# A change to a kernel

A Trainium2 kernel in raw Bass. Each change is traced through the code before it is run; then its result is given, and at the end why.

## The inputs

From the reference program:

~~~python
kernel_name = 'mk_gnn_preln_d1_gnn_r8_1a4c0d'
_drawn_inputs = setup_inputs
def setup_inputs(seed: int=0):
    np.random.seed(seed)
    _w = jnp.asarray
    def _rec_inputs():
        import jax
        import jax.numpy as jnp
        _gk = jax.random.key(seed)
        x = -0.0005121 + 1.001 * jax.random.normal(jax.random.fold_in(_gk, 1), (6250, 64), jnp.float32)
        _s = jax.random.randint(jax.random.fold_in(_gk, 2), (100000,), 0, 6250, jnp.int32)
        _d = jax.random.randint(jax.random.fold_in(_gk, 3), (100000,), 0, 6250, jnp.int32)
        _loop = jnp.arange(6250, dtype=jnp.int32)
        src = jnp.concatenate([_s, _d, _loop])
        dst = jnp.concatenate([_d, _s, _loop])
        _o = jnp.argsort(dst, stable=True)
        src = src[_o]
        dst = dst[_o]
        edge_attr_64 = -8.16379e-05 + 0.999858 * jax.random.normal(jax.random.fold_in(_gk, 12), (206250, 64), jnp.float32)
        return (x, src, dst, edge_attr_64)
    x, src, dst, edge_attr_64 = _rec_inputs()
    def _L0_gnn_setup():
        import jax, jax.numpy as jnp
        import numpy as np
        N_NODES = 6250
        N_EDGES = 200000
        HID = 64
        key = jax.random.key(seed)
        ks = jax.random.split(key, 8)
        node_feat = jax.random.normal(ks[0], (N_NODES, HID), dtype=jnp.float32)
        edge_feat = jax.random.normal(ks[1], (N_EDGES, HID), dtype=jnp.float32)
        src = jax.random.randint(ks[2], (N_EDGES,), 0, N_NODES, dtype=jnp.int32)
        dst = jax.random.randint(ks[3], (N_EDGES,), 0, N_NODES, dtype=jnp.int32)
        s1 = 1.0 / np.sqrt(HID)
        s2 = 1.0 / np.sqrt(2 * HID)
        W1 = jax.random.uniform(ks[4], (HID, 2 * HID), jnp.float32, -s1, s1)
        b1 = jax.random.uniform(ks[5], (2 * HID,), jnp.float32, -s1, s1)
        W2 = jax.random.uniform(ks[6], (2 * HID, HID), jnp.float32, -s2, s2)
        b2 = jax.random.uniform(ks[7], (HID,), jnp.float32, -s2, s2)
        return {'node_feat': node_feat, 'edge_feat': edge_feat, 'src': src, 'dst': dst, 'W1': W1, 'b1': b1, 'W2': W2, 'b2': b2}
    _L0_gnn_all = _L0_gnn_setup()
    _L0_gnn_in = {k: v for k, v in _L0_gnn_all.items() if k in ('W1', 'b1', 'W2', 'b2')}
    del _L0_gnn_all
    return {'x': x, 'src': src, 'dst': dst, 'edge_attr_64': edge_attr_64, 'L0_gnn_W1': _L0_gnn_in['W1'], 'L0_gnn_b1': _L0_gnn_in['b1'], 'L0_gnn_W2': _L0_gnn_in['W2'], 'L0_gnn_b2': _L0_gnn_in['b2']}
def setup_inputs(seed=0):
    import zlib
    import numpy as np
    out = dict(_drawn_inputs(seed))
    spreads = {}
    factors = {'L0_gnn_b1': 7.07, 'L0_gnn_b2': 3.761}
    for name, (base, spread) in spreads.items():
        noise = np.random.default_rng([zlib.crc32(name.encode()), seed]).standard_normal(out[name].shape)
        drawn = base * np.exp(spread * noise) if base else spread * noise
        out[name] = jnp.asarray(drawn.astype(out[name].dtype))
    for name, factor in factors.items():
        out[name] = (out[name] * factor).astype(out[name].dtype)
    return out
~~~

## The kernel

This version passes the check below. Parts that the changes do not touch are left out, as marked.

~~~python
import numpy as np
import concourse.bass as bass
from concourse import mybir
from contextlib import ExitStack
def build_gnn_layer(nc, x, src, dst, edge, w1, b1, w2, b2, out):
    f32, i32, bf16 = mybir.dt.float32, mybir.dt.int32, mybir.dt.bfloat16
    ALU = mybir.AluOpType
    ACT = mybir.ActivationFunctionType
    AX = mybir.AxisListType
    P = 128
    N, F = x.shape
    E = dst.shape[0]
    HID = w1.shape[1]
    EPS = 1e-5
    NT = -(-N // P)
    NLAST = N - (NT - 1) * P
    SLOTS = 64
    LAST = NT // 2
    DTS = LAST + 1
    HALF = 56
    assert NT % 2 == 1 and 2 * HALF >= NLAST and HALF % 8 == 0
    ROWP, STEP = 125, 66
    PER = E // ROWP
# ... lines 24 to 29 stand in the diff
    SLOT_EDGES = 4
    TILES_E = CK * KK
    BATCH = 32
    HI = 50
# ... lines 34 to 48 left out
    def share(number, first, last, turn):
        if not first <= turn <= last:
            return range(0)
# ... lines 52 to 57 stand in the diff
        def sb(name, shape, dt=f32):
            return ctx.enter_context(nc.sbuf_tensor(name, shape, dt))
        def ps(name, shape, dt=f32):
            return ctx.enter_context(nc.psum_tensor(name, shape, dt))
        def sem(name):
            return ctx.enter_context(nc.semaphore(name))
        x_sb = sb("x_sb", [P, NT, F])
        h_sb = sb("h_sb", [P, NT, F])
        h_parts = sb("h_parts", [P, NT, 3, F], bf16)
        counts = [sb(f"counts{b}", [P, NT, 2 * P], bf16) for b in range(2)]
        arena = [counts[b][:, :, :].rearrange("p s q -> p (s q)") for b in range(2)]
        edges = [sb(f"edges{b}", [P, CK, KK * F]) for b in range(SLOT_EDGES)]
# ... lines 70 to 92 stand in the diff
        shift_f = sb("shift_f", [P, 1])
        cnt = [sb(f"cnt{b}", [P, 2]) for b in range(2)]
        node_f = sb("node_f", [P, NT + 1])
        g2 = [sb(f"g2_{b}", [P, 2, STEP], i32) for b in range(2)]
        below = [sb(f"below{b}", [P, 2, STEP], bf16) for b in range(2)]
        ell_idx = [sb(f"ell_idx{b}", [P, 2], i32) for b in range(2)]
# ... lines 99 to 107 left out
        pad_sb = sb("pad_sb", [SLOTS, 2])
        low_row = sb("low_row", [P, 2, CK])
        win_tab = sb("win_tab", [P, 2, CK, W])
        iota_lo = sb("iota_lo", [P, P], bf16)
# ... lines 112 to 116 left out
        ones_b = sb("ones_b", [P, P], bf16)
# ... lines 118 to 122 left out
        var = sb("var", [P, NT])
        std = sb("std", [P, NT])
        rstd = sb("rstd", [P, NT])
        eps_col = sb("eps_col", [P, 1])
        w1_sb = sb("w1_sb", [2 * F, HID])
        w2_sb = sb("w2_sb", [HID, F])
        b1_col = sb("b1_col", [HID, 1])
        b2_all = sb("b2_all", [P, F])
# ... lines 131 to 138 stand in the diff
        flag_f = sb("flag_f", [1, 1])
        flag_i = sb("flag_i", [1, 1], i32)
        g_dst = sb("g_dst", [P, 1], i32)
# ... lines 142 to 154 left out
        row_ps = turn_ps[:, 208:208 + NT]
        shift_ps = turn_ps[:, 260:261]
# ... lines 157 to 172 stand in the diff
        shifted, shift_made = sem("shifted"), sem("shift_made")
        idx_made, r0_set, r0_made = sem("idx_made"), sem("r0_set"), sem("r0_made")
        ell_in = [sem("ell_in0"), sem("ell_in1")]
        matched, turned, codes_made = sem("matched"), sem("turned"), sem("codes_made")
        hots_made, counted, copied = sem("hots_made"), sem("counted"), sem("copied")
        dst_rows_in = [sem("dst_rows_in0"), sem("dst_rows_in1")]
        rel_made, rel_turned, rel_copied, e_hots = sem("rel_made"), sem("rel_turned"), sem("rel_copied"), sem("e_hots")
        edges_in = [sem(f"edges_in{b}") for b in range(SLOT_EDGES)]
        edges_done, sums_done = sem("edges_done"), sem("sums_done")
        agg_copied, hid_made, relu_made = sem("agg_copied"), sem("hid_made"), sem("relu_made")
        rows_made, rows_added = sem("rows_made"), sem("rows_added")
        rows_out = [sem("rows_out0"), sem("rows_out1")]
        far_found, worst_made, worst_turned, flag_made = (
            sem("far_found"), sem("worst_made"), sem("worst_turned"), sem("flag_made"))
        def bc(ap, shape):
            return ap.to_broadcast(shape)
# ... lines 189 to 203 stand in the diff
                    sp.dma_start(x_sb[:, lo:full, :],
                                 x[lo * P:full * P, :].rearrange("(t p) f -> p t f", p=P)).then_inc(x_in[s], 16)
                    if hi == NT:
# ... lines 207 to 221 stand in the diff
                    for c in range(0, CK, CK // 2):
                        sp.dma_start(edges[t % SLOT_EDGES][:, c:c + CK // 2, :],
                                     edge[bass.ds(first + c * CHUNK, RANGE // 2), :].rearrange(
# ... lines 225 to 229 left out
                def store_rows(f):
                    sp.wait_ge(rows_added, f + 1)
                    if f < LAST:
                        sp.dma_start(out[2 * f * P:(2 * f + 2) * P, :].rearrange("(h p) f -> p h f", p=P),
# ... lines 234 to 240 stand in the diff
                        _, firsts = nc.values_load_multi_w_load_instructions(
                            r0_i[0:1, 2 * j:2 * j + 2], engines=[mybir.EngineType.SP], min_val=0, max_val=E - RANGE,
                            skip_runtime_bounds_check_because="held to the last range of edges")
                    else:
                        firsts = [E - RANGE]
                    if j >= 2:
# ... lines 247 to 255 stand in the diff
                        store_rows(j - 2)
                store_rows(DTS - 2)
                store_rows(DTS - 1)
                sp.wait_ge(h_out, 16)
                sp.wait_ge(rows_out[0], 16 * (LAST // 2 + 1))
# ... lines 261 to 286 stand in the diff
                        act.wait_ge(hots_made, 4 * (j - 1))
                    nc.scalar.copy(codes[j % 2][:, :, :, :],
                                   bc(codes_ps.rearrange("p (c i o) -> p c i o", c=2, o=1), [P, 2, P, 2])
# ... lines 290 to 297 left out
                def copy_agg(f):
# ... lines 299 to 302 left out
                    cols = 2 * P if f < LAST else 2 * HALF
                    nc.scalar.copy(agg_sb[:, 0:cols], sum_ps[f % 2][:, 0:cols]).then_inc(agg_copied, 1)
                def relu(f):
                    act.wait_ge(hid_made, f + 1)
                    act.wait_ge(w_in, 80)
                    if f >= 1:
                        act.wait_ge(rows_made, f)
                    cols = 2 * P if f < LAST else 2 * HALF
                    nc.scalar.activation(hid_sb[:, 0:cols], hid_ps[:, 0:cols], ACT.Relu,
                                         bias=b1_col[:, 0:1]).then_inc(relu_made, 1)
                def copy_counts(j, u):
                    g = step_index(j, u)
                    act.wait_ge(counted, g + 1)
                    half = P if j < LAST else HALF
                    nc.scalar.copy(
# ... lines 318 to 335 stand in the diff
                            take_codes(j + 1)
                relu(DTS - 2)
# ... lines 338 to 340 left out
            def _(pool):
                steps = [0]
                def chain(instruction):
                    steps[0] += 1
                    instruction.then_inc(pool_step, 1)
                    pool.wait_ge(pool_step, steps[0])
# ... lines 347 to 367 left out
                def edge_tables():
                    last_shift = float(NLAST - (31 * 4 + 16))
                    nc.gpsimd.tensor_scalar(tile_base[:, :], iota_p[0:2 * CK, :], float(CK), None, ALU.is_ge)
                    nc.gpsimd.tensor_scalar(low_row[:, 0, :], low_raw[:, 0:CK], 0.0, float(P - W), ALU.max, ALU.min)
                    chain(nc.gpsimd.tensor_scalar(low_row[:, 1, :], low_raw[:, 0:CK], last_shift, 0.0, ALU.add, ALU.max))
                    nc.gpsimd.tensor_scalar(tile_base[:, :], tile_base[:, :], float(P), None, ALU.mult)
                    chain(nc.gpsimd.tensor_scalar(low_row[:, 1, :], low_row[:, 1, :], float(P - W), None, ALU.min))
                    for v in range(2):
                        last = nc.gpsimd.tensor_tensor(
                            win_tab[:, v, :, :],
                            bc(iota_w[:, :].rearrange("p (o w) -> p o w", o=1), [P, CK, W]),
                            bc(low_row[:, v, :].rearrange("p (c o) -> p c o", o=1), [P, CK, W]), ALU.add)
                    chain(last)
                    pool.sem_inc(const_made, 1)
                def gather_rows(j):
                    if j >= 2:
                        pool.wait_ge(below_made, j - 1)
                    for h in range(tiles_in(j)):
                        t = 2 * j + h
                        nc.gpsimd.indirect_dma_start(
                            out=g2[j % 2][:, h, :], out_offset=None, in_=dst.rearrange("(r e) -> r e", e=STEP),
# ... lines 389 to 394 stand in the diff
                    for h in range(n):
                        last = nc.gpsimd.tensor_scalar(below[j % 2][:, h, :], g2[j % 2][:, h, :],
                                                       node_f[:, 2 * j + h:2 * j + h + 1], None, ALU.is_lt)
                    last.then_inc(below_made, 1)
                def place_ranges(j):
                    n = tiles_in(j)
                    if j >= 2:
                        pool.wait_ge(ell_in[j % 2], 32 * (j // 2))
                    pool.wait_ge(rp_made, j + 1)
# ... lines 404 to 410 stand in the diff
                    else:
                        pool.wait_ge(shift_made, 1)
                        nc.gpsimd.tensor_copy(ell_idx[j % 2][0:HALF, 1:2], shift_f[0:HALF, :]).then_inc(idx_made, 1)
                def gather_slots(j):
                    pool.wait_ge(idx_made, j + 1 + (j == LAST))
                    if j >= 2:
                        pool.wait_ge(turned, j - 1)
                    for h in range(2):
# ... lines 419 to 425 stand in the diff
                    n = tiles_in(j)
                    pool.wait_ge(dst_rows_in[j % 2], 32 * (j // 2) + 16 * n)
                    if j >= 2:
                        pool.wait_ge(rel_turned, j - 1)
# ... lines 430 to 458 stand in the diff
                                                ALU.add).then_inc(bias_added, 1)
                make_rel(DTS - 1)
            @block.vector
            def _(dve):
                steps = [0]
                def chain(instruction):
                    steps[0] += 1
                    instruction.then_inc(dve_step, 1)
                    dve.wait_ge(dve_step, steps[0])
# ... lines 468 to 470 left out
                def subtract_mean(s):
                    at = slice(CUTS[s], CUTS[s + 1])
                    dve.wait_ge(x_in[s], 16 * x_slice_dmas(s))
                    chain(nc.vector.tensor_reduce(mean[:, at], x_sb[:, at, :], AX.X, ALU.add))
                    chain(nc.vector.tensor_scalar(mean[:, at], mean[:, at], 1.0 / F, None, ALU.mult))
                    nc.vector.tensor_tensor(h_sb[:, at, :], x_sb[:, at, :], per_node(mean, s),
                                            ALU.subtract).then_inc(mean_sub, 1)
                def variance(s):
                    at = slice(CUTS[s], CUTS[s + 1])
                    dve.wait_ge(squared, s + 1)
                    nc.vector.tensor_reduce(var[:, at], sq_sb[:, at, :], AX.X, ALU.add).then_inc(var_made, 1)
                def normalize():
                    dve.wait_ge(std_made, 1)
                    chain(nc.vector.reciprocal(rstd[:, :], std[:, :]))
                    for s in range(SLICES):
                        part = h_sb[:, CUTS[s]:CUTS[s + 1], :]
                        nc.vector.scalar_tensor_tensor(out=part, in0=part, scalar=0.0, in1=per_node(rstd, s),
                                                       op0=ALU.max, op1=ALU.mult).then_inc(h_made, 1)
                def find_rows():
                    dve.wait_ge(dst_in, 48)
# ... lines 491 to 520 stand in the diff
                    n = tiles_in(j)
# ... lines 522 to 524 left out
                def match(j):
                    dve.wait_ge(ell_in[j % 2], 32 * (j // 2 + 1))
                    if j >= 2:
                        dve.wait_ge(turned, j - 1)
                    words = ell[j % 2][:, :, :, :].rearrange("p h s w -> p (h s w)")
                    nodes, his = words.bitcast(f32)[:, 1::2], words.bitcast(bf16)[:, 1::4]
                    for h in range(2):
                        at = slice(h * SLOTS, (h + 1) * SLOTS)
                        col = 2 * j + h
                        last = nc.vector.scalar_tensor_tensor(out=hi_m[j % 2][:, at], in0=nodes[:, at],
                                                              scalar=node_f[:, col:col + 1], in1=his[:, at],
                                                              op0=ALU.not_equal, op1=ALU.add)
                    last.then_inc(matched, 1)
                def hots(j, b):
                    n = 4 * j + b
                    pairs = batch_pairs(j, b)
                    first = b * BATCH
                    dve.wait_ge(codes_made, j + 1)
                    if n >= 2:
                        dve.wait_ge(counted, batch_end(n - 2) + 1)
                    def one(out_ap, table_ap, which, width):
                        return nc.vector.tensor_tensor(
                            out_ap.rearrange("p i (a t) -> p i a t", t=2),
                            bc(table_ap.rearrange("p (o a t) -> p o a t", o=1, t=2), [P, pairs, width // 2, 2]),
                            bc(codes[j % 2][:, which, first:first + pairs, :].rearrange("p i (o t) -> p i o t", o=1),
                               [P, pairs, width // 2, 2]), ALU.is_equal)
                    one(lo_hot[n % 2][:, 0:pairs, :], iota_lo[:, :], 0, P)
                    one(hi_hot[n % 2][:, 0:pairs, :], iota_hi[:, :], 1, HI).then_inc(hots_made, 1)
                def edge_hots(m, h):
# ... lines 554 to 557 left out
                    nc.vector.tensor_tensor(
# ... lines 559 to 561 left out
                        ALU.is_equal).then_inc(e_hots, 1)
                def add_rows(f):
# ... lines 564 to 569 left out
                    nc.vector.tensor_tensor(o_sb[f % 2][:, 0:n, :],
                                            out_ps[:, 0:n * F].rearrange("p (h f) -> p h f", f=F),
                                            x_sb[:, 2 * f:2 * f + n, :], ALU.add).then_inc(rows_added, 1)
# ... lines 573 to 578 stand in the diff
                        last = nc.vector.tensor_scalar(far_c[:, v, 1, :], low_row[:, v, :], iota_p[:, 0:1], None, ALU.is_le)
                    chain(last)
                    chain(nc.vector.tensor_reduce(far_t[:, 1:5], far_c[:, :, :, :], AX.X, ALU.add))
                    nc.vector.tensor_scalar(far_t[:, 1:5:2], far_t[:, 1:5:2], -float(CHUNK), None, ALU.mult)
                    chain(nc.vector.tensor_scalar(far_t[:, 2:5:2], far_t[:, 2:5:2], float(CHUNK), None, ALU.mult))
# ... lines 584 to 597 stand in the diff
                def make_flag():
                    dve.wait_ge(worst_turned, 1)
                    chain(nc.vector.tensor_reduce(flag_f[:, :], worst_ps[0:1, :], AX.X, ALU.max))
                    chain(nc.vector.tensor_scalar(flag_f[:, :], flag_f[:, :], 0.0, 1.0, ALU.max, ALU.min))
                    nc.vector.tensor_copy(flag_i[:, :], flag_f[:, :]).then_inc(flag_made, 1)
# ... lines 603 to 624 stand in the diff
                            edge_hots(j - 1, 1)
                        if b == 1 and j + 1 < DTS:
# ... lines 627 to 641 left out
                add_rows(DTS - 1)
            @block.tensor
# ... lines 644 to 653 stand in the diff
                def turn_codes(j):
# ... lines 655 to 661 left out
                def turn_rel(j):
# ... lines 663 to 668 left out
                    for k in range(KK):
                        last = nc.tensor.transpose(rel_ps[:, k * 2 * CK:k * 2 * CK + n],
                                                   rel_rows[j % 2][0:n, k:CHUNK:KK], ident[0:n, 0:n])
                    last.then_inc(rel_turned, 1)
                def count(j, u):
# ... lines 674 to 679 left out
                    for i in range(8):
                        at = u % 4 * 8 + i
                        for h in range(2):
                            rows = slice(h * SLOTS, (h + 1) * SLOTS)
                            last = nc.tensor.matmul(count_ps[g % 2][:, h, i * NT:(i + 1) * NT],
                                                    lo_hot[n % 2][rows, at, :], hi_hot[n % 2][rows, at, 0:NT],
                                                    start=True, stop=True)
                    last.then_inc(counted, 1)
# ... lines 688 to 700 left out
                def edge_sums(m, h, tiles):
                    t = 2 * m + h
                    for i in tiles:
# ... lines 704 to 712 left out
                        if i == TILES_E - 1:
                            last.then_inc(edges_done, 1)
# ... lines 715 to 717 left out
                def hidden(f):
                    cols = 2 * P if f < LAST else 2 * HALF
# ... lines 720 to 724 left out
                def rows(f):
                    pe.wait_ge(relu_made, f + 1)
                    for h in range(tiles_in(f)):
                        n = P if f < LAST else NLAST
                        last = nc.tensor.matmul(out_ps[0:n, h * F:(h + 1) * F], hid_sb[:, h * P:h * P + n], w2_sb[:, :],
                                                start=True, stop=True)
                    last.then_inc(rows_made, 1)
                turn_codes(0)
                for j in range(DTS + 1):
                    m, f = j - 1, j - 2
                    for v in range(8):
# ... lines 736 to 738 left out
                        if f >= 0 and v == 0:
                            if f == 0:
                                pe.wait_ge(w_in, 80)
# ... lines 742 to 744 left out
                        if m >= 0:
# ... lines 746 to 752 stand in the diff
                            if v == 7:
                                last.then_inc(sums_done, 1)
# ... lines 755 to 761 left out
                        if j == LAST - 2 and v == 6:
                            pe.wait_ge(rp_made, DTS)
# ... lines 764 to 766 left out
                        if j == LAST and v == 4:
                            pe.wait_ge(r0_set, LAST)
                            pe.wait_ge(rel_copied, DTS)
# ... lines 770 to 779 left out
        g_cleared, g_in, g_gath, g_hots, g_sums, g_adds, g_cols, g_turn = [
            sem(s) for s in ("g_cleared", "g_in", "g_gathered", "g_hot_made", "g_summed", "g_added", "g_col_made", "g_turn")]
        g_hid, g_relu, g_rows, g_out_made, g_out = [
            sem(s) for s in ("g_hid_made", "g_relu_made", "g_rows_made", "g_out_made", "g_out")]
# ... lines 784 to 789 left out
        with nc.If(anew):
            with nc.Block() as block:
                @block.sync
                def _(sp):
                    def load(lo, n):
                        sp.wait_ge(g_adds, n * NT + 1)
# ... lines 796 to 908 left out
~~~

## The check

Each version is built for the chip and then run in the instruction-level simulator with its race detector on. The run must end, and the outputs must be finite and agree with the reference within bounds. A version can fail by a data race, a semaphore race, a deadlock, NaN or inf, wrong values, a read of memory that it has not written, or a refusal by the build. The simulator fills memory that was never written with NaN and refuses most reads of bytes that still belong to an earlier tile. The race detector takes semaphore waits and drains, with what follows from them, as order. Queue order serves between TensorE's matmuls and transposes, except in the row-tile case below; on another engine it does not order a compute instruction's write after an earlier compute instruction's read, whatever the distance. It also counts as data races, when nothing orders them, two engines on one PSUM bank and 32-partition quadrant, reads included; two matmuls from different row tiles of one tiling mode into one bank and quadrant; and two Pool instructions in which different Q7 cores both read or both write the same 16 partitions, the cores being counted from each operand's start partition. A wait on an engine's compute instruction covers its earlier compute instructions. Most reads of SBUF or PSUM bytes last written under another tensor's name are refused, padding included.

## Change 1, to the kernel above

~~~diff
--- before.py
+++ after.py
@@ -24,6 +24,10 @@
     PR = PER // STEP
     ROWS = ROWP * PR
     assert ROWS * STEP == E
+    PR_A = 4
+    PER_A, PER_B = PR_A * STEP, (PR - PR_A) * STEP
+    E_A = ROWP * PER_A
+    EARLY = 3
     CK, KK, W = 18, 2, 24
     CHUNK = P * KK
     RANGE = CK * CHUNK
@@ -52,6 +56,7 @@
         n, t = last - first + 1, turn - first
         return range(number * t // n, number * (t + 1) // n)
     h_dram = nc.dram_tensor("h_rows", (P * NT, F), f32, kind="Internal").ap()
+    comb_early = nc.dram_tensor("comb_early", (E_A + SLOTS, 2), i32, kind="Internal").ap()
     comb_dram = nc.dram_tensor("comb_rows", (E + SLOTS, 2), i32, kind="Internal").ap()
     ctx = ExitStack()
     with ctx:
@@ -70,23 +75,31 @@
         e_hot = [sb(f"e_hot{b}", [P, TILES_E, W]) for b in range(2)]
         lo_hot = [sb(f"lo_hot{b}", [P, BATCH, P], bf16) for b in range(2)]
         hi_hot = [sb(f"hi_hot{b}", [P, BATCH, HI], bf16) for b in range(2)]
-        dst_sb = sb("dst_sb", [ROWP, PER + 1], i32)
-        comb_sb = arena[0][0:ROWP, 0:4 * PER]
-        src_sb = arena[0][0:ROWP, 4 * PER:6 * PER].bitcast(i32)
-        a_eq = arena[0][0:ROWP, 6 * PER:6 * PER + PR * NT]
-        assert 6 * PER + PR * NT <= NT * 2 * P
+        dst_sb = sb("dst_sb", [ROWP, PER], i32)
+        dst_next = sb("dst_next", [ROWP, 2], i32)
+        comb_a = arena[0][0:ROWP, 0:4 * PER_A]
+        comb_b = arena[1][0:ROWP, 2 * NT * F:2 * NT * F + 4 * PER_B]
+        src_sb = lo_hot[1][:, :, :].rearrange("p i w -> p (i w)")[0:ROWP, 0:2 * PER].bitcast(i32)
+        a_eq = arena[0][0:ROWP, 4 * PER_A:4 * PER_A + PR * HI]
+        assert 2 * NT * F + 4 * PER_B <= NT * 2 * P and 2 * PER <= BATCH * P
         sq_sb = arena[1][:, 0:2 * NT * F].bitcast(f32).rearrange("p (t f) -> p t f", f=F)
         l_hot = arena[1][0:ROWP, 2 * NT * F:2 * NT * F + PR * P]
-        a_lt = arena[1][0:ROWP, 2 * NT * F + PR * P:2 * NT * F + PR * (P + NT)]
-        assert 2 * NT * F + PR * (P + NT) <= NT * 2 * P
+        a_lt = arena[1][0:ROWP, 2 * NT * F + PR * P:2 * NT * F + PR * (P + HI)]
+        assert 2 * NT * F + PR * (P + HI) <= NT * 2 * P
         hi_i = edges[2][:, :, :].rearrange("p c e -> p (c e)")[0:ROWP, 0:PER].bitcast(i32)
         lo_i = edges[3][:, :, :].rearrange("p c e -> p (c e)")[0:ROWP, 0:PER].bitcast(i32)
         agg = arena[0].bitcast(f32)
-        out_of_order = h_sb[0:ROWP, :, :].rearrange("p t f -> p (t f)")[:, 0:PER]
+        combs = [comb_a, comb_b]
+        comb_codes = [ap.rearrange("p (e q) -> p e q", q=4) for ap in combs]
+        comb_nodes = [ap.bitcast(f32).rearrange("p (e q) -> p e q", q=2)[:, :, 1] for ap in combs]
+        rest_sb = sq_sb
+        def tops(ap):
+            return ap[:, :, :].rearrange("p t f -> p (t f)").bitcast(bf16).rearrange("p (t f q) -> p t f q", t=NT, q=2)[:, :, :, 1]
+        out_of_order = h_sb[0:ROWP, :, :].rearrange("p t f -> p (t f)")[:, 0:PER + 1]
         first_a = sb("first_a", [ROWP, PR], i32)
         first_b = sb("first_b", [ROWP, PR], i32)
-        first_af = sb("first_af", [ROWP, PR, 1], bf16)
-        first_bf = sb("first_bf", [ROWP, PR, 1], bf16)
+        first_af = sb("first_af", [ROWP, PR, 2], bf16)
+        first_bf = sb("first_bf", [ROWP, PR, 2], bf16)
         row_i = sb("row_i", [P, NT], i32)
         row_base = sb("row_base", [P, NT])
         rp_f = sb("rp_f", [P, NT + 1])
@@ -131,8 +144,8 @@
         agg_sb = sb("agg_sb", [P, 2 * P])
         hid_sb = sb("hid_sb", [P, 2 * P])
         o_sb = [sb(f"o_sb{b}", [P, 2, F]) for b in range(2)]
-        far_w = sb("far_w", [P, 6])
-        far_t = sb("far_t", [P, 6])
+        far_w = sb("far_w", [P, 7])
+        far_t = sb("far_t", [P, 7])
         far_d = sb("far_d", [P, 3, NT])
         far_c = sb("far_c", [P, 2, 2, CK])
         worst = sb("worst", [P, 1])
@@ -157,16 +170,20 @@
         next_ps = turn_ps[:, 264:264 + NT]
         base_ps = turn_ps[:, 320:320 + NT]
         worst_ps = turn_ps[:, 376:376 + P]
-        SLICES = 2
+        SLICES = 4
         CUTS = [NT * s // SLICES for s in range(SLICES + 1)]
-        dst_in, src_in, w_in = sem("dst_in"), sem("src_in"), sem("w_in")
+        dst_in, next_in, w_in = sem("dst_in"), sem("next_in"), sem("w_in")
+        src_in = [sem("src_in0"), sem("src_in1")]
         x_zero = sem("x_zero")
         x_in = [sem(f"x_in{s}") for s in range(SLICES)]
         const_made, pool_step, dve_step = sem("const_made"), sem("pool_step"), sem("dve_step")
-        split_made, comb_made, comb_out = sem("split_made"), sem("comb_made"), sem("comb_out")
+        split_made, early_out, comb_out = sem("split_made"), sem("early_out"), sem("comb_out")
+        late_out = sem("late_out")
+        comb_made = [sem("comb_made0"), sem("comb_made1")]
         first_made, rows_found, rows_made_idx = sem("first_made"), sem("rows_found"), sem("rows_made_idx")
         mean_sub, squared, var_made, std_made = sem("mean_sub"), sem("squared"), sem("var_made"), sem("std_made")
         h_made, h_out, part_made, rest_made = sem("h_made"), sem("h_out"), sem("part_made"), sem("rest_made")
+        rest_in_parts = sem("rest_in_parts")
         bias_added = sem("bias_added")
         rows_in = [sem("rows_in0"), sem("rows_in1")]
         below_made, cnt_made, rp_made = sem("below_made"), sem("cnt_made"), sem("rp_made")
@@ -189,15 +206,15 @@
         with nc.Block() as block:
             def x_slice_dmas(s):
                 return (CUTS[s] < NT - 1) + (CUTS[s + 1] == NT)
+            cols = [slice(0, PER_A), slice(PER_A, PER)]
+            def chunk(ap, c):
+                return ap[0:E_A].rearrange("(p e) -> p e", p=ROWP) if c == 0 else ap[E_A:E].rearrange("(p e) -> p e", p=ROWP)
+            def comb_rows(ap):
+                return ap.rearrange("(p e) w -> p (e w)", p=ROWP)
             @block.sync
             def _(sp):
-                sp.dma_start(dst_sb[:, 0:PER], dst.rearrange("(p e) -> p e", e=PER)).then_inc(dst_in, 16)
-                with nc.allow_non_contiguous_dma(reason="the first dst of each following row"):
-                    sp.dma_start(dst_sb[0:ROWP - 1, PER:PER + 1],
-                                 dst[PER:E].rearrange("(p e) -> p e", e=PER)[:, 0:1]).then_inc(dst_in, 16)
-                sp.dma_start(dst_sb[ROWP - 1:ROWP, PER:PER + 1],
-                             dst[E - 1:E].rearrange("(p e) -> p e", e=1)).then_inc(dst_in, 16)
-                sp.dma_start(src_sb, src.rearrange("(p e) -> p e", e=PER)).then_inc(src_in, 16)
+                sp.dma_start(dst_sb[:, cols[0]], chunk(dst, 0)).then_inc(dst_in, 16)
+                sp.dma_start(dst_sb[0:64, cols[1]], chunk(dst, 1)[0:64, :]).then_inc(dst_in, 16)
                 for s in range(SLICES):
                     lo, hi = CUTS[s], CUTS[s + 1]
                     full = min(hi, NT - 1)
@@ -207,15 +224,10 @@
                         sp.wait_ge(x_zero, 1)
                         sp.dma_start(x_sb[0:NLAST, NT - 1, :], x[(NT - 1) * P:N, :]).then_inc(x_in[s], 16)
                 sp.wait_ge(const_made, 1)
+                sp.dma_start(comb_early[E_A:E_A + SLOTS, :], pad_sb[:, :].bitcast(i32)).then_inc(early_out, 16)
                 sp.dma_start(comb_dram[E:E + SLOTS, :], pad_sb[:, :].bitcast(i32)).then_inc(comb_out, 16)
-                sp.wait_ge(comb_made, 3)
-                sp.dma_start(comb_dram[0:E, :].rearrange("(p e) w -> p (e w)", p=ROWP),
-                             comb_sb.bitcast(i32)).then_inc(comb_out, 16)
-                sp.dma_start(w1_sb[0:F, :], w1[:, :]).then_inc(w_in, 16)
-                sp.dma_start(w1_sb[F:2 * F, :], w1[:, :]).then_inc(w_in, 16)
-                sp.dma_start(w2_sb[:, :], w2[:, :]).then_inc(w_in, 16)
-                sp.dma_start(b1_col[:, :], b1[:].rearrange("(p o) -> p o", o=1)).then_inc(w_in, 16)
-                sp.dma_start(b2_all[:, :], b2[:].rearrange("(o f) -> o f", o=1).to_broadcast([P, F])).then_inc(w_in, 16)
+                sp.wait_ge(comb_made[0], 3)
+                sp.dma_start(comb_rows(comb_dram[0:E_A, :]), comb_a.bitcast(i32)).then_inc(comb_out, 16)
                 def load_edges(t, first):
                     if t >= SLOT_EDGES:
                         sp.wait_ge(edges_done, t - SLOT_EDGES + 1)
@@ -234,7 +246,12 @@
                                      o_sb[f % 2][:, :, :]).then_inc(rows_out[f % 2], 16)
                     else:
                         sp.dma_start(out[2 * f * P:N, :], o_sb[f % 2][0:NLAST, 0, :]).then_inc(rows_out[f % 2], 16)
-                sp.wait_ge(comb_made, 3)
+                def load_weights():
+                    sp.dma_start(w1_sb[0:F, :], w1[:, :]).then_inc(w_in, 16)
+                    sp.dma_start(w1_sb[F:2 * F, :], w1[:, :]).then_inc(w_in, 16)
+                    sp.dma_start(w2_sb[:, :], w2[:, :]).then_inc(w_in, 16)
+                    sp.dma_start(b1_col[:, :], b1[:].rearrange("(p o) -> p o", o=1)).then_inc(w_in, 16)
+                    sp.dma_start(b2_all[:, :], b2[:].rearrange("(o f) -> o f", o=1).to_broadcast([P, F])).then_inc(w_in, 16)
                 for j in range(DTS):
                     if j < LAST:
                         sp.wait_ge(r0_made, j + 1)
@@ -247,9 +264,22 @@
                         sp.wait_ge(rel_made, j - 1)
                     for h in range(tiles_in(j)):
                         load_dst_rows(j, h, firsts[h])
+                    if j == 1:
+                        sp.wait_ge(comb_made[1], 3)
+                        sp.dma_start(comb_rows(comb_dram[E_A:E, :]), comb_b.bitcast(i32)
+                                     ).then_inc(late_out, 16)
+                        load_weights()
                     for h in range(tiles_in(j)):
                         load_edges(2 * j + h, firsts[h])
-                    if j == 1:
+                    if j == 2:
+                        with nc.allow_non_contiguous_dma(reason="the dst that follows each row"):
+                            sp.dma_start(dst_next[:, 0:1], dst[PER_A:PER_A + E_A].rearrange("(p e) -> p e", e=PER_A)[:, 0:1]
+                                         ).then_inc(next_in, 16)
+                            sp.dma_start(dst_next[0:ROWP - 1, 1:2],
+                                         dst[E_A + PER_B:E].rearrange("(p e) -> p e", e=PER_B)[:, 0:1]).then_inc(next_in, 16)
+                        sp.dma_start(dst_next[ROWP - 1:ROWP, 1:2], dst[E - 1:E].rearrange("(p e) -> p e", e=1)
+                                     ).then_inc(next_in, 16)
+                    if j == 3:
                         sp.wait_ge(h_made, SLICES)
                         sp.dma_start(h_dram.rearrange("(t p) f -> p t f", p=P), h_sb[:, :, :]).then_inc(h_out, 16)
                     if j >= 2:
@@ -261,26 +291,37 @@
                 sp.wait_ge(rows_out[1], 16 * ((LAST + 1) // 2))
             @block.scalar
             def _(act):
-                comb4 = comb_sb.rearrange("p (e q) -> p e q", q=4)
+                act.dma_start(dst_sb[64:ROWP, cols[1]], chunk(dst, 1)[64:ROWP, :]).then_inc(dst_in, 16)
+                for c in range(2):
+                    act.dma_start(src_sb[:, cols[c]], chunk(src, c)).then_inc(src_in[c], 16)
                 act.wait_ge(dst_in, 48)
-                nc.scalar.copy(comb_sb.bitcast(f32).rearrange("p (e q) -> p e q", q=2)[:, :, 1],
-                               dst_sb[:, 0:PER]).then_inc(comb_made, 1)
-                act.wait_ge(split_made, 1)
-                nc.scalar.copy(comb4[:, :, 1], hi_i).then_inc(comb_made, 1)
-                act.wait_ge(split_made, 2)
-                nc.scalar.copy(comb4[:, :, 0], lo_i).then_inc(comb_made, 1)
+                for c in range(2):
+                    if c == 1:
+                        act.wait_ge(rows_found, 1)
+                    nc.scalar.copy(comb_nodes[c], dst_sb[:, cols[c]]).then_inc(comb_made[c], 1)
+                    if c == 0:
+                        act.wait_ge(split_made, 1)
+                        nc.scalar.copy(comb_codes[c][:, :, 1], hi_i[:, cols[c]]).then_inc(comb_made[c], 1)
+                        act.wait_ge(split_made, 2)
+                        nc.scalar.copy(comb_codes[c][:, :, 0], lo_i[:, cols[c]]).then_inc(comb_made[c], 1)
+                        act.wait_ge(comb_made[c], 3)
+                        act.dma_start(comb_rows(comb_early[0:E_A, :]), comb_a.bitcast(i32)
+                                      ).then_inc(early_out, 16)
                 for s in range(SLICES):
                     at = slice(CUTS[s], CUTS[s + 1])
                     act.wait_ge(mean_sub, s + 1)
                     nc.scalar.activation(sq_sb[:, at, :], h_sb[:, at, :], ACT.Square).then_inc(squared, 1)
-                act.wait_ge(var_made, SLICES)
-                nc.scalar.activation(std[:, :], var[:, :], ACT.Sqrt, bias=eps_col[:, 0:1],
-                                     scale=1.0 / F).then_inc(std_made, 1)
-                act.wait_ge(h_made, SLICES)
-                nc.scalar.copy(h_parts[:, :, 0, :], h_sb[:, :, :]).then_inc(part_made, 1)
+                def root():
+                    act.wait_ge(var_made, SLICES)
+                    nc.scalar.activation(std[:, :], var[:, :], ACT.Sqrt, bias=eps_col[:, 0:1],
+                                         scale=1.0 / F).then_inc(std_made, 1)
                 def take_part(part):
-                    act.wait_ge(rest_made, part)
-                    nc.scalar.copy(h_parts[:, :, part, :], sq_sb).then_inc(part_made, 1)
+                    if part == 0:
+                        act.wait_ge(h_made, SLICES)
+                        nc.scalar.copy(h_parts[:, :, 0, :], tops(h_sb)).then_inc(part_made, 1)
+                    else:
+                        act.wait_ge(rest_made, 1)
+                        nc.scalar.copy(h_parts[:, :, 1, :], tops(rest_sb)).then_inc(part_made, 1)
                 def take_codes(j):
                     act.wait_ge(turned, j + 1)
                     if j >= 2:
@@ -318,18 +359,24 @@
                         counts[j % 2][:, :, 0:2 * half].rearrange("p s (h i) -> p h s i", h=2)[:, :, :, 8 * u:8 * u + 8],
                         count_ps[g % 2][:, :, 0:8 * NT].rearrange("p h (i s) -> p h s i", s=NT)).then_inc(copied, 1)
                 take_codes(0)
+                root()
                 for j in range(DTS + 1):
                     f = j - 2
                     if f >= 0:
                         copy_agg(f)
+                    if j == 0:
+                        act.wait_ge(comb_out, 32)
+                    if j == 1:
+                        act.wait_ge(rest_in_parts, 1)
+                        act.wait_ge(late_out, 16)
                     for u in range(steps_of(j) if j < DTS else 0):
                         copy_counts(j, u)
                         if u == 1 and f >= 0:
                             relu(f)
                         if j == 0 and u == 3:
+                            take_part(0)
+                        if j == 0 and u == 11:
                             take_part(1)
-                        if j == 0 and u == 10:
-                            take_part(2)
                         if u == min(7, steps_of(j) - 1):
                             take_rel(j)
                         if u == 9 and j + 1 < DTS:
@@ -389,6 +436,8 @@
                             in_offset=bass.IndirectOffsetOnAxis(ap=row_i[:, t:t + 1], axis=0)).then_inc(rows_in[j % 2], 16)
                 def find_below(j):
                     n = tiles_in(j)
+                    if j < EARLY:
+                        return
                     pool.wait_ge(rows_in[j % 2], 32 * (j // 2) + 16 * n)
                     if j >= 2:
                         pool.wait_ge(cnt_made, j - 1)
@@ -404,7 +453,8 @@
                     if j < LAST:
                         nc.gpsimd.tensor_scalar(r0_f[0:1, 2 * j:2 * j + n], rp_f[0:1, 2 * j:2 * j + n],
                                                 float(E - RANGE), None, ALU.min).then_inc(r0_set, 1)
-                    nc.gpsimd.tensor_copy(ell_idx[j % 2][:, 0:n], rp_f[:, 2 * j:2 * j + n]).then_inc(idx_made, 1)
+                    nc.gpsimd.tensor_scalar(ell_idx[j % 2][:, 0:n], rp_f[:, 2 * j:2 * j + n],
+                                            float(E_A if j < EARLY else E), None, ALU.min).then_inc(idx_made, 1)
                     if j < LAST:
                         pool.wait_ge(r0_set, j + 1)
                         nc.gpsimd.tensor_copy(r0_i[0:1, 2 * j:2 * j + n], r0_f[0:1, 2 * j:2 * j + n]).then_inc(r0_made, 1)
@@ -419,7 +469,7 @@
                         rows = HALF if j == LAST and h == 1 else P
                         nc.gpsimd.indirect_dma_start(
                             out=ell[j % 2][0:rows, h, :, :].rearrange("p s w -> p (s w)"), out_offset=None,
-                            in_=comb_dram[:, :],
+                            in_=(comb_early if j < EARLY else comb_dram)[:, :],
                             in_offset=bass.IndirectOffsetOnAxis(ap=ell_idx[j % 2][0:rows, h:h + 1], axis=0)
                         ).then_inc(ell_in[j % 2], 16)
                 def make_rel(j):
@@ -430,29 +480,39 @@
                     nc.gpsimd.tensor_scalar(rel_rows[j % 2][0:n * CK, :], dst_rows[j % 2][0:n * CK, :],
                                             float(2 * j * P), tile_base[0:n * CK, 0:1],
                                             ALU.subtract, ALU.subtract).then_inc(rel_made, 1)
-                def rest_of_h(part):
-                    whole = h_sb[:, :, :] if part == 0 else sq_sb
-                    pool.wait_ge(part_made, part + 1)
-                    if part:
-                        pool.wait_ge(rest_made, part)
-                    nc.gpsimd.tensor_tensor(sq_sb, whole, h_parts[:, :, part, :], ALU.subtract).then_inc(rest_made, 1)
+                def rests_of_h():
+                    pool.wait_ge(h_made, SLICES)
+                    nc.gpsimd.tensor_tensor(rest_sb, h_sb[:, :, :], tops(h_sb), ALU.subtract).then_inc(rest_made, 1)
+                    pool.wait_ge(rest_made, 1)
+                    nc.gpsimd.tensor_tensor(h_parts[:, :, 2, :], rest_sb, tops(rest_sb), ALU.subtract
+                                            ).then_inc(rest_in_parts, 1)
+                def cast_split():
+                    pool.wait_ge(split_made, 3)
+                    nc.gpsimd.tensor_copy(comb_codes[1][:, :, 1], hi_i[:, cols[1]]).then_inc(comb_made[1], 1)
+                    pool.wait_ge(split_made, 4)
+                    nc.gpsimd.tensor_copy(comb_codes[1][:, :, 0], lo_i[:, cols[1]]).then_inc(comb_made[1], 1)
+                edge_tables()
                 pool.wait_ge(rows_made_idx, 1)
                 gather_rows(0)
                 for j in range(DTS):
-                    if j + 1 < DTS:
+                    if j == 1:
+                        cast_split()
+                    if j + 1 < DTS and j + 1 != 2:
                         gather_rows(j + 1)
                     find_below(j)
                     place_ranges(j)
                     if j == 0:
+                        pool.wait_ge(early_out, 32)
+                    if j == EARLY:
                         pool.wait_ge(comb_out, 32)
+                        pool.wait_ge(late_out, 16)
                     gather_slots(j)
-                    if j == 0:
-                        edge_tables()
-                    if j < 2:
-                        rest_of_h(j)
                     if j >= 1:
                         make_rel(j - 1)
-                    if j == 2:
+                    if j == 1:
+                        rests_of_h()
+                        gather_rows(2)
+                    if j == 3:
                         pool.wait_ge(w_in, 80)
                         nc.gpsimd.tensor_tensor(x_sb[:, :, :], x_sb[:, :, :],
                                                 bc(b2_all[:, :].rearrange("p (o f) -> p o f", o=1), [P, NT, F]),
@@ -491,30 +551,40 @@
                     firsts = dst_sb[:, 0:PER:STEP]
                     nc.vector.tensor_scalar(first_a[:, :], firsts, 7, None, ALU.logical_shift_right)
                     chain(nc.vector.tensor_scalar(first_b[:, :], firsts, P - 1, None, ALU.bitwise_and))
-                    nc.vector.tensor_copy(first_af[:, :, 0], first_a[:, :])
-                    chain(nc.vector.tensor_copy(first_bf[:, :, 0], first_b[:, :]))
+                    for values, source in ((first_af, first_a), (first_bf, first_b)):
+                        last = nc.vector.tensor_copy(values[:, :, :],
+                                                     bc(source[:, :].rearrange("p (k o) -> p k o", o=1), [ROWP, PR, 2]))
+                    chain(last)
                     dve.wait_ge(const_made, 1)
                     def against(out_ap, table_ap, values, width, op):
                         return nc.vector.tensor_tensor(
-                            out_ap.rearrange("p (k w) -> p k w", w=width),
-                            bc(table_ap.rearrange("p (o w) -> p o w", o=1), [ROWP, PR, width]),
-                            bc(values[:, :, :], [ROWP, PR, width]), op)
+                            out_ap.rearrange("p (k w t) -> p k w t", w=width // 2, t=2),
+                            bc(table_ap.rearrange("p (o w t) -> p o w t", o=1, t=2), [ROWP, PR, width // 2, 2]),
+                            bc(values[:, :, :].rearrange("p k (o t) -> p k o t", o=1), [ROWP, PR, width // 2, 2]), op)
                     against(l_hot, iota_lo[0:ROWP, :], first_bf, P, ALU.is_gt)
-                    against(a_eq, iota_lo[0:ROWP, 0:NT], first_af, NT, ALU.is_equal)
-                    against(a_lt, iota_lo[0:ROWP, 0:NT], first_af, NT, ALU.is_gt).then_inc(first_made, 1)
-                def split_src():
-                    dve.wait_ge(src_in, 16)
-                    nc.vector.tensor_scalar(hi_i, src_sb, 7, 1, ALU.logical_shift_right,
+                    against(a_eq, iota_lo[0:ROWP, 0:HI], first_af, HI, ALU.is_equal)
+                    against(a_lt, iota_lo[0:ROWP, 0:HI], first_af, HI, ALU.is_gt).then_inc(first_made, 1)
+                def split_src(c):
+                    dve.wait_ge(src_in[c], 16)
+                    nc.vector.tensor_scalar(hi_i[:, cols[c]], src_sb[:, cols[c]], 7, 1, ALU.logical_shift_right,
                                             ALU.logical_shift_left).then_inc(split_made, 1)
-                    nc.vector.tensor_scalar(lo_i, src_sb, P - 1, None, ALU.bitwise_and).then_inc(split_made, 1)
+                    nc.vector.tensor_scalar(lo_i[:, cols[c]], src_sb[:, cols[c]], P - 1, None,
+                                            ALU.bitwise_and).then_inc(split_made, 1)
                 def take_rows():
                     dve.wait_ge(rows_found, 1)
                     chain(nc.vector.tensor_scalar(row_base[:, :], row_ps, -1.0, 0.0, ALU.add, ALU.max))
                     nc.vector.tensor_copy(row_i[:, :], row_base[:, :]).then_inc(rows_made_idx, 1)
                     dve.wait_ge(rows_made_idx, 1)
                     chain(nc.vector.tensor_scalar(row_base[:, :], row_base[:, :], float(STEP), None, ALU.mult))
+                def find_below(j):
+                    dve.wait_ge(rows_in[j % 2], 32 * (j // 2 + 1))
+                    nc.vector.tensor_tensor(below[j % 2][:, :, :], g2[j % 2][:, :, :],
+                                            bc(node_f[:, 2 * j:2 * j + 2].rearrange("p (h o) -> p h o", o=1), [P, 2, STEP]),
+                                            ALU.is_lt).then_inc(below_made, 1)
                 def count_below(j):
                     n = tiles_in(j)
+                    if j < EARLY:
+                        find_below(j)
                     dve.wait_ge(below_made, j + 1)
                     nc.vector.tensor_reduce(cnt[j % 2][:, 0:n], below[j % 2][:, 0:n, :], AX.X, ALU.add).then_inc(cnt_made, 1)
                 def set_pointers(j):
@@ -573,6 +643,7 @@
                 def limits():
                     nc.vector.memset(far_t[:, 0:1], float(SLOTS))
                     nc.vector.memset(far_t[:, 5:6], 0.0)
+                    nc.vector.memset(far_t[:, 6:7], float(E_A - SLOTS))
                     for v in range(2):
                         nc.vector.tensor_scalar(far_c[:, v, 0, :], low_row[:, v, :], float(W - 1), iota_p[:, 0:1],
                                                 ALU.add, ALU.is_lt)
@@ -584,14 +655,18 @@
                 def how_far():
                     dve.wait_ge(far_found, 1)
                     dve.wait_ge(h_out, 16)
+                    dve.wait_ge(next_in, 48)
                     nc.vector.memset(far_w[:, :], 0.0)
-                    chain(nc.vector.tensor_tensor(out_of_order, dst_sb[:, 0:PER], dst_sb[:, 1:PER + 1], ALU.is_gt))
+                    nc.vector.tensor_tensor(out_of_order[:, 0:PER - 1], dst_sb[:, 0:PER - 1], dst_sb[:, 1:PER], ALU.is_gt)
+                    chain(nc.vector.tensor_tensor(out_of_order[:, PER - 1:PER + 1], dst_sb[:, PER_A - 1:PER:PER_B],
+                                                  dst_next[:, :], ALU.is_gt))
                     nc.vector.tensor_reduce(far_w[0:ROWP, 5:6], out_of_order, AX.X, ALU.max)
                     nc.vector.tensor_tensor(far_d[:, 0, :], next_ps, rp_f[:, 0:NT], ALU.subtract)
                     chain(nc.vector.tensor_tensor(far_d[:, 1, :], base_ps, rp_f[:, 0:NT], ALU.subtract))
                     chain(nc.vector.tensor_tensor(far_d[:, 2, :], far_d[:, 0, :], far_d[:, 1, :], ALU.subtract))
                     nc.vector.tensor_reduce(far_w[:, 0:1], far_d[:, 0, :], AX.X, ALU.max)
                     nc.vector.tensor_reduce(far_w[:, 1:3], far_d[:, 1:3, 0:NT - 1], AX.X, ALU.max)
+                    nc.vector.tensor_copy(far_w[:, 6:7], base_ps[:, 2 * EARLY:2 * EARLY + 1])
                     chain(nc.vector.tensor_copy(far_w[:, 3:5], far_d[:, 1:3, NT - 1]))
                     chain(nc.vector.tensor_tensor(far_w[:, :], far_w[:, :], far_t[:, :], ALU.subtract))
                     nc.vector.tensor_reduce(worst[:, :], far_w[:, :], AX.X, ALU.max).then_inc(worst_made, 1)
@@ -603,22 +678,26 @@
                 nc.vector.memset(x_sb[:, NT - 1, :], 0.0).then_inc(x_zero, 1)
                 nc.vector.memset(eps_col[:, :], EPS)
                 find_rows()
-                split_src()
+                split_src(0)
                 take_rows()
-                for s in range(SLICES):
-                    subtract_mean(s)
+                subtract_mean(0)
                 count_below(0)
                 set_pointers(0)
+                for s in range(1, SLICES):
+                    subtract_mean(s)
+                match(0)
                 for s in range(SLICES):
                     variance(s)
-                normalize()
+                split_src(1)
                 count_below(1)
                 set_pointers(1)
-                match(0)
+                hots(0, 0)
+                normalize()
                 dve.wait_ge(const_made, 3)
                 for j in range(DTS):
                     for b in range(batches_of(j)):
-                        hots(j, b)
+                        if j > 0 or b > 0:
+                            hots(j, b)
                         if b == 0 and j >= 1:
                             edge_hots(j - 1, 0)
                         if b == 1 and j >= 1:
@@ -644,10 +723,10 @@
             def _(pe):
                 pe.wait_ge(first_made, 1)
                 for k in range(PR):
-                    nc.tensor.matmul(row_ps, l_hot[:, k * P:(k + 1) * P], a_eq[:, k * NT:(k + 1) * NT],
+                    nc.tensor.matmul(row_ps, l_hot[:, k * P:(k + 1) * P], a_eq[:, k * HI:k * HI + NT],
                                      start=(k == 0), stop=False, skip_group_check=True)
                 for k in range(PR):
-                    last = nc.tensor.matmul(row_ps, ones_b[0:ROWP, :], a_lt[:, k * NT:(k + 1) * NT],
+                    last = nc.tensor.matmul(row_ps, ones_b[0:ROWP, :], a_lt[:, k * HI:k * HI + NT],
                                             start=False, stop=(k == PR - 1), skip_group_check=True)
                 last.then_inc(rows_found, 1)
                 pe.wait_ge(const_made, 2)
@@ -746,7 +825,8 @@
                             if v == 0:
                                 pe.wait_ge(copied, step_index(m, 0) + steps_of(m))
                                 if m == 0:
-                                    pe.wait_ge(part_made, 3)
+                                    pe.wait_ge(part_made, 2)
+                                    pe.wait_ge(rest_in_parts, 1)
                                 if m >= 2:
                                     pe.wait_ge(agg_copied, m - 1)
                             last = sums(m, share(NT, 0, 7, v))
~~~

### Trace

1. Hunks in order.
 - Constants: PR_A=4, PER_A=264, PER_B=1386, E_A=33000, EARLY=3.
 - DRAM: `comb_early` is added.
 - SBUF: `dst_next`; `comb_a` and `a_eq` in arena 0; `comb_b`, `l_hot`, `a_lt` in arena 1; `src_sb` in `lo_hot[1]`; doubled `first_af`/`first_bf`; far tables of 7 columns.
 - SLICES becomes 4. Semaphores: `next_in`, two `src_in`, `early_out`, `late_out`, two `comb_made`, `rest_in_parts`.
 - SP: chunked dst loads, pad and comb stores, weights at j=1, `dst_next` at j=2, `h_out` at j=3.
 - ACT: one dst and two src loads, chunked copies, `root`, parts 0 and 1.
 - Pool: early table, `rests_of_h`, `cast_split`, earlier `edge_tables`, later `gather_rows(2)`, bias at j=3.
 - DVE: pair layout, split chunks, `find_below` for j<3, new order, far column 6.
 - PE: stride HI, new part waits.

2. Layout sizes. `comb_a` is arena 0 [0,1056) and `a_eq` [1056,2306). In arena 1, `sq_sb` is [0,6272), `l_hot` [6272,9472), `a_lt` [9472,10722), `comb_b` [6272,11816), under 12544. `src_sb` uses 3300 of 4096. New SBUF is about 116 bytes, small growth.

3. Chunk indices. 125·264=33000 and 125·1386=173250, total 206250. `dst_sb[:,0:PER:STEP]` gives 4 firsts from A and 21 from B, each the first of a 66-edge DRAM row, since 264=4·66 and 1386=21·66. The matmuls only count firsts below a node, so their order does not matter. The slice `k*HI:k*HI+NT` matches width 50, and 25·2=50 fits the pair view. `dst_in` gets exactly three increments of 16 for the wait of 48.

4. Does `comb_b` overwrite `l_hot` or `a_lt` too soon? ACT does `act.wait_ge(rows_found, 1)` first. Pool waits `split_made` 3, incremented by DVE after `take_rows`, which waits `rows_found`. Both follow the last PE read. ACT fills the fp32 word and Pool the two bf16 halves, so no bytes overlap. SP waits `comb_made[1]` 3, the total of 1+2.

5. `hi_i` and `lo_i` lie in `edges[2]` and `edges[3]`. SP at j=0 loads slots 0 and 1 only; at j=1 it waits `comb_made[1]` 3 before slots 2 and 3. The chunk 0 reads by ACT are covered by `comb_made[0]` 3. Ordered.

6. Is `src_sb` overwritten by `hots(0,1)` while `split_src(1)` may still read it? Queue order does not serve on DVE. Between them, `count_below(1)` issues `find_below(1)` with an increment of `below_made` and then waits for 2. That covers the split reads. `hots(0,0)` touches only `lo_hot[0]`.

7. Among the constants read before DVE's `const_made` 3: `node_f` in `find_below(0)`, `iota_hi` in `hots(0,0)`. DVE has waited `rows_in[0]` 32; Pool issues that gather after `edge_tables`, whose `chain(last)` covers every earlier Pool instruction. Closed. `edge_tables` now sits nearer to the makers of `low_raw` and `iota_p`; those lines are left out, so nothing printed shows a missing chain.

8. `below_made` has two incrementing engines. DVE raises it to 1, 2, 3; Pool's first is `find_below(3)`. Can Pool's come before DVE's third? Pool at j=2 waits `rp_made` 3 in `place_ranges(2)`, which follows `count_below(2)`. So the order is fixed. `gather_rows(2)` waits 1, protecting `g2[0]`; `gather_rows(3)` waits 2. DVE's `below[0]` rewrite for j=2 follows its reduce for j=0, covered by the `below_made` 2 wait. Pool's `below[1]` at j=3 waits `cnt_made` 2. `rows_in` waits are 32, 32, 64 on DVE, then 64 at j=3 on Pool, each the full total issued so far on that semaphore or gated.

9. Early DRAM table: Pool waits `early_out` 32 (pad plus `comb_a`), the full total. The index is capped at 33000, and 64 rows reach 33064, the table's end. Six tiles hold about 768·33=25344 edges, so no needed edge is missing; far column 6 compares `base_ps[6]` with 32936 and stays negative. At j=3 Pool waits `comb_out` 32 and `late_out` 16 before `comb_dram`.

10. Arena 0 is overwritten by `copy_counts(0,0)`. The SP read is closed by `act.wait_ge(comb_out, 32)`. Does ACT's own DMA to `comb_early` stay open? `counted` follows `hots`, `codes_made`, `turned`, `matched` and `ell_in`, and the gather follows Pool's wait on `early_out` 32. Transitively ordered.

11. Arena 1 is overwritten by `copy_counts(1,0)`. Pool's reads are closed by `rest_in_parts`, the DMA by `late_out`, the DVE variance reads through `h_made`. ACT's own read in `take_part(1)` at u=11 precedes copies 12 to 15. PE's wait for a free count bank is in left-out lines, but the unchanged scheme had the same shape at u=10; printed lines show no opening. For g=16, two count banks imply `copied` 15, whose source follows u=11.

12. Splitting of h: the top half of each fp32 word is a truncated bf16; the rest is exact; the second rest fits the third bf16 part. Pool's second subtraction waits `rest_made` 1. PE waits `part_made` 2 and `rest_in_parts` 1, so all three parts exist. Pool touches SBUF only, starting at partition 0.

13. Deadlock walk. `hots(0,0)` needs `codes_made` 1, which needs slots 0; Pool reaches them with `rp_made` 1, `idx_made` 1 and `early_out` 32, all set by earlier DVE, Pool, ACT and SP work. `root` follows `take_codes(0)` and needs four variances, already issued; `normalize` then runs. Pool at j=1 needs `split_made` 4, `rp_made` 2, `dst_rows_in` 32, `h_made` 4, all before the DVE loop or at SP j=0. ACT at u=11 waits `rest_made`, which needs nothing later from ACT. No cycle.

14. The bias moves to Pool j=3. SP at j=2 waits in `store_rows(0)` for `rows_added` 1, which needs `bias_added`. Pool j=3 needs `dst_rows` of j=2 for `make_rel(2)`, loaded before that store, plus weights from SP j=1 and `rp_made` 4. The DVE placement of `set_pointers(3)` is left out; entering the loop with pointers 0 and 1 set points to trip 1, ahead of row 0's addition. No printed cycle.

15. Order check: columns 263 and 1649 come from `PER_A-1:PER:PER_B`, two elements. `dst_next` rows read dst[264+264p] and dst[33000+1386(p+1)], with dst[E-1] last; `next_in` reaches 48. The A-to-B neighbour comparison stays non-decreasing. Width 1651 fits `h_sb`, after `h_out`. All columns are initialised; the `far_w` zeroing is chained before the later writes. The x slices have cuts 0, 12, 24, 36, 49, and the last expects two DMAs.

16. Weighing: no failing place was found. The riskiest new access is ACT's `comb_a` DMA against the first counts copy, closed by Pool's `pool.wait_ge(early_out, 32)`; next is the reuse of `lo_hot[1]`, closed by `dve.wait_ge(below_made, j + 1)`. Residual doubt lies in left-out constant lines. A pass is forecast.

Verdict before the run: it passes the check (chance of passing: 80 in 100).

### Result

The version passed the check. It also gave the right result on a Trainium2 chip.

## Why change 1 passed

A near version failed with a semaphore race:

~~~text
SemaphoreRace: SP (I-114) increments semaphore 115:comb_out from 32 to 48 and is not ordered after Activation (I-1093)'s wait for it >= 32, which can be met by SP (I-62) (incremented it to 16), SP (I-64) (incremented it to 32) and also by SP (I-64) (incremented it to 32) and this update: on hardware the wait may pass after either.
~~~

From that version to this one:

~~~diff
--- before.py
+++ after.py
@@ -179,4 +179,5 @@
         const_made, pool_step, dve_step = sem("const_made"), sem("pool_step"), sem("dve_step")
         split_made, early_out, comb_out = sem("split_made"), sem("early_out"), sem("comb_out")
+        late_out = sem("late_out")
         comb_made = [sem("comb_made0"), sem("comb_made1")]
         first_made, rows_found, rows_made_idx = sem("first_made"), sem("rows_found"), sem("rows_made_idx")
@@ -267,5 +268,5 @@
                         sp.wait_ge(comb_made[1], 3)
                         sp.dma_start(comb_rows(comb_dram[E_A:E, :]), comb_b.bitcast(i32)
-                                     ).then_inc(comb_out, 16)
+                                     ).then_inc(late_out, 16)
                         load_weights()
                     for h in range(tiles_in(j)):
@@ -368,5 +369,5 @@
                     if j == 1:
                         act.wait_ge(rest_in_parts, 1)
-                        act.wait_ge(comb_out, 48)
+                        act.wait_ge(late_out, 16)
                     for u in range(steps_of(j) if j < DTS else 0):
                         copy_counts(j, u)
@@ -504,5 +505,6 @@
                         pool.wait_ge(early_out, 32)
                     if j == EARLY:
-                        pool.wait_ge(comb_out, 48)
+                        pool.wait_ge(comb_out, 32)
+                        pool.wait_ge(late_out, 16)
                     gather_slots(j)
                     if j >= 1:
~~~

The place where the near version broke is the readiness count of the combined rows. SP puts 16 on `comb_out` for the pad rows and 16 for `comb_a`. ACT waits `act.wait_ge(comb_out, 32)` before it writes counts over arena 0, where `comb_a` is the DMA's source. The later `comb_b` store follows `sp.wait_ge(comb_made[1], 3)` and, earlier on SP, the wait for `r0_made` 2; neither needs ACT to have passed its `comb_out` wait. ACT's share of that count comes from its early copy, before its `comb_out` wait, so nothing makes the late store follow the wait, and nothing makes it follow the completion of the two stores that the wait counts.

In the near version that store also raised `comb_out`. The message states the result: SP's increment from 32 to 48 is not ordered after Activation's wait for at least 32, which different increments could meet. The deciding rule comes from the message and the checker's terms. The Trainium skill's DMA page gives the chip reason: two DMAs in flight on one semaphore can fill each other's count before the earlier one has fully landed.

The passing lines put the store on `late_out`. `comb_out` then stops at 32, so every wait for 32 needs both stores. ACT waits `late_out` 16 before overwriting arena 1, and Pool waits `comb_out` 32 and `late_out` 16 before gathering from `comb_dram` at `j == EARLY`. No chip run of the near version is shown; the passing one ran on a chip with the right result.

The trace in hindsight. The forecast was right, but only partly for the deciding reason. Step 9 noted that Pool waits for both semaphores, and step 10 leaned on `act.wait_ge(comb_out, 32)`. Neither asked whether the `comb_b` store could help meet that wait, which is what the separate `late_out` settles. Steps 6 and 8 correctly closed the reuse of `lo_hot[1]` and the two engines raising `below_made`.

Step 2 is false at "about 116 bytes": the declared sizes add -4 and 8 for dst, 100 for the doubled firsts and 8 for the far tables, 112 in all. Steps 7, 11, 13 and 14 rested partly on left-out lines for constants, bank waits, pointer placement and row addition; the pass leaves those doubts without a fault in this run.

To carry over. When a change adds a later DMA to a stream whose semaphore already has a waiter on a lower total, check that the new increment is ordered after that wait or after the increments that the wait counts, or that it has its own semaphore with a wait at each consumer and each reuse of its source.
